# A change to a kernel

A Trainium2 kernel in raw Bass. Each change is traced through the code before it is run; then its result is given, and at the end why.

## The inputs

From the reference program:

~~~python
kernel_name = 'mk_seq_preln_d1_jaxref_r4_6bef95'
~~~

The reference program's inputs, by name, type and shape:

~~~text
L0_attn_x: float32 [16, 512, 256]
L0_attn_Wq: float32 [256, 256]
L0_attn_bq: float32 [256]
L0_attn_Wk: float32 [256, 256]
L0_attn_bk: float32 [256]
L0_attn_Wv: float32 [256, 256]
L0_attn_bv: float32 [256]
L0_attn_Wo: float32 [256, 256]
L0_attn_bo: float32 [256]
L0_attn_J_attn: float32 [16, 16, 16]
L0_attn_lambda_attn: float32 []
L0_ffn_ln_scale: float32 [256]
L0_ffn_ln_bias: float32 [256]
L0_ffn_gate_w: float32 [8, 256]
L0_ffn_Wg: float32 [8, 256, 512]
L0_ffn_Wu: float32 [8, 256, 512]
L0_ffn_Wd: float32 [8, 512, 256]
L0_ffn_sWg: float32 [256, 512]
L0_ffn_sWu: float32 [256, 512]
L0_ffn_sWd: float32 [512, 256]
~~~

## The kernel

This version passes the check below. Parts that the changes do not touch are left out, as marked.

~~~python
import concourse.bass as bass
from concourse import mybir
from contextlib import ExitStack
F32 = mybir.dt.float32
F32R = mybir.dt.float32r
BF16 = mybir.dt.bfloat16
I32 = mybir.dt.int32
ALU = mybir.AluOpType
ACT = mybir.ActivationFunctionType
AX = mybir.AxisListType
P = 128
NB, S, D = 16, 512, 256
H, HD = 16, 16
KT = D // P
TT = S // P
NT = NB * TT
HG = 4
G = H // HG
PG = P // HD
NE, INTER = 8, 512
IT = INTER // P
EPS = 1e-5
MASK = -1e30
LOWEST = -3e38
NSLOT = 2 * NT + NE - 1
ZR = 3
EARLY = 4
LEAD = 8
STEPS = G * TT
STRIP = 2 * HD
PART_PAIRS = ((0, 0), (0, 1), (1, 0))
SPLIT_STEPS = (3, 5, 8, 9, 11, 12)
PROLOGUE, TAIL = -1, NB
BEYOND = 1 << 14
XW = D + 16
class Batch:
# ... lines 37 to 39 left out
        self.par = off % 2
        self.quad = off % 4
        self.fixed = isinstance(i, int)
    def plus(self, k):
        return Batch(self.i, self.off + k, self.pace)
    def half(self):
        return self.off // 2 if self.fixed else self.i * (self.pace // 2) + self.off // 2
    def at_least(self, n):
        return (not self.fixed) or self.off >= n
    def at_most(self, n):
        return (not self.fixed) or self.off <= n
def over_batches(eng, batch):
    for b in range(PROLOGUE, TAIL + 1):
        batch(Batch(0, b))
PIECES = [
# ... lines 55 to 71 left out
PER_BATCH = {"xt": 2, "k": 2, "q": 2, "qj": 2, "v": 2, "mt": G, "out": 2, "gt": 2, "lg": 1}
def piece_exists(b, rel):
    d = b.plus(rel)
    return d.at_least(0) and d.at_most(NB - 1)
def pieces_at(b, n, place):
    found = []
# ... lines 78 to 89 left out
def build(nc, x, wqT, bq, wkT, bk, wvT, bv, woT, bo, J, lam, lns, lnb, gwT, Wg, Wu, Wd, sWg, sWu, sWd, out):
    x_v = x.rearrange("b (t p) d -> b p t d", p=P)
    rec_d = nc.dram_tensor("rec_d", [2, KT, PG, S], F32, kind="Internal").ap()
    whi_d = nc.dram_tensor("whi_d", [NE, P, 3, KT, S], F32, kind="Internal").ap()
    wlo_d = nc.dram_tensor("wlo_d", [NE, P, 3, KT, S], BF16, kind="Internal").ap()
    x1_d = nc.dram_tensor("x1_d", [NB, P, TT, D], F32, kind="Internal").ap()
    xs_d = nc.dram_tensor("xs_d", [NSLOT * P, XW], F32, kind="Internal").ap()
    top = ExitStack()
    with top:
        def sbt(ctx, name, shape, dt=F32):
            return ctx.enter_context(nc.sbuf_tensor(name, shape, dt))
        ident = sbt(top, "ident", [P, P])
        slot_e = sbt(top, "slot_e", [1, NSLOT], I32)
        xs_zeroed = top.enter_context(nc.semaphore("xs_zeroed"))
        with ExitStack() as mid:
# ... lines 105 to 111 left out
            with ExitStack() as c:
                attention_stage(nc, c, sbt, x_v, wqT, bq, wkT, bk, wvT, bv, woT, bo, J, lam,
                                rec_d, x1_d, xs_d, ident, ones, mv2, eps, xs_zeroed,
                                lns, lnb, gwT, gws, gwb, lgT, Wg, Wu, Wd, whi_d, wlo_d, (sWg, sWu, sWd), shared)
            pos = sbt(mid, "pos", [P, NT, 2], I32)
# ... lines 117 to 124 left out
def attention_stage(nc, ctx, sbt, x_v, wqT, bq, wkT, bk, wvT, bv, woT, bo, J, lam,
                    rec_d, x1_d, xs_d, ident, ones, mv2, eps, xs_zeroed,
                    lns, lnb, gwT, gws, gwb, lgT, Wg, Wu, Wd, whi_d, wlo_d, shared_weights, shared):
    def sb(name, shape, dt=F32):
        return sbt(ctx, name, shape, dt)
    def sem(name):
        return ctx.enter_context(nc.semaphore(name))
# ... lines 132 to 150 left out
    with nc.cleanup_on_exit(), ExitStack() as c1:
# ... lines 152 to 155 left out
        s_w = nc.alloc_semaphore("s_w")
        s_j = nc.alloc_semaphore("s_j")
        s_x = [nc.alloc_semaphore(f"s_x{r}") for r in range(EARLY)]
        s_kz = nc.alloc_semaphore("s_kz")
        s_jz = nc.alloc_semaphore("s_jz")
        s_id0 = nc.alloc_semaphore("s_id0")
        s_id = nc.alloc_semaphore("s_id")
        s_st = nc.alloc_semaphore("s_st")
        s_ag = nc.alloc_semaphore("s_ag")
        s_ep = nc.alloc_semaphore("s_ep")
        s_sq = nc.alloc_semaphore("s_sq")
        block = c1.enter_context(nc.Block())
        @block.sync
        def _(sp):
            for r in range(EARLY):
                sp.dma_start(xs1[:, r], x_v[r]).then_inc(s_x[r], 16)
            sp.wait_ge(s_w, 16 * 16)
            sp.wait_ge(s_j, 16 * H)
        @block.scalar
        def _(act):
            for t, src in ((wq, wqT), (wk, wkT), (wv, wvT), (wo, woT)):
                act.dma_start(t[:], src.rearrange("(k p) n -> p k n", p=P)).then_inc(s_w, 16)
            for g in range(2):
                for t, src in ((bq_c, bq), (bk_c, bk)):
                    act.dma_start(t[:, g:g + 1], src[g * P:(g + 1) * P].rearrange("(p o) -> p o", o=1)).then_inc(s_w, 16)
            act.dma_start(bv_b[:], bv.rearrange("(o n) -> o n", o=1).to_broadcast([P, D])).then_inc(s_w, 16)
            act.dma_start(bo_b[:], bo.rearrange("(o n) -> o n", o=1).to_broadcast([P, D])).then_inc(s_w, 16)
            act.dma_start(lam_b[:], lam.rearrange("(o n) -> o n", o=1).to_broadcast([P, 1])).then_inc(s_w, 16)
            act.dma_start(gw[:], gwT.rearrange("(k p) n -> p k n", p=P)).then_inc(s_w, 16)
            for k in range(KT):
                for t, src in ((sc, lns), (bi, lnb)):
                    act.dma_start(t[:, k:k + 1], src[k * P:(k + 1) * P].rearrange("(p o) -> p o", o=1)).then_inc(s_w, 16)
            act.wait_ge(s_jz, 1)
            for h in range(H):
                r = (h % PG) * HD
                act.dma_start(jb[r:r + HD, h // PG, r:r + HD], J[h]).then_inc(s_j, 16)
            act.wait_ge(s_ep, 1)
            act.wait_ge(s_ag, EARLY * TT)
            nc.scalar.activation(rstd1[:, 0:EARLY * TT], mv1[:, 0:EARLY * TT, 1], ACT.Sqrt, bias=eps[:, 0:1]).then_inc(s_sq, 1)
        @block.gpsimd
        def _(pool):
            nc.gpsimd.memset(jb[:], 0.0).then_inc(s_jz, 1)
            nc.gpsimd.memset(zrows[:], 0.0).then_inc(s_id0, 1)
            nc.gpsimd.memset(ident[:], 0.0).then_inc(s_id0, 1)
            nc.gpsimd.memset(maskrow[:], 0.0).then_inc(s_id0, 1)
            nc.gpsimd.memset(ones[:], 1.0).then_inc(s_id0, 1)
            pool.wait_ge(s_id0, 4)
            nc.gpsimd.affine_select(out=ident[:], in_=ident[:], compare_op=ALU.not_equal, fill=1.0, base=0,
                                    pattern=[[-1, P]], channel_multiplier=1).then_inc(s_id, 1)
            own = maskrow[:, S - P:S]
            nc.gpsimd.affine_select(out=own, in_=own, compare_op=ALU.is_ge, fill=MASK, base=0,
                                    pattern=[[-1, P]], channel_multiplier=1).then_inc(s_id, 1)
            pool.wait_ge(s_id, 2)
            pool.wait_ge(s_jz, 1)
            nc.gpsimd.tensor_copy(ones_r[:], ones[:]).then_inc(s_kz, 1)
            nc.gpsimd.memset(gwp[:], 0.0).then_inc(s_kz, 1)
            pool.wait_ge(s_kz, 2)
            pool.wait_ge(s_w, 16 * 16)
            nc.gpsimd.tensor_scalar(bq_q[:], bq_c[:], 0.25, None, ALU.mult)
            for k in range(KT):
                nc.gpsimd.tensor_scalar(gws[:, k], gw[:, k], sc[:, k:k + 1], None, ALU.mult)
                nc.gpsimd.tensor_scalar(gwp[:, k, 0:NE], gw[:, k], sc[:, k:k + 1], None, ALU.mult)
                nc.gpsimd.tensor_scalar(gwb[:, k], gw[:, k], bi[:, k:k + 1], None, ALU.mult)
            pool.wait_ge(s_j, 16 * H)
            nc.gpsimd.tensor_scalar(jb[:], jb[:], lam_b[:, 0:1], None, ALU.mult).then_inc(s_id, 1)
        @block.vector
        def _(dve):
            nc.vector.memset(eps[:], EPS).then_inc(s_ep, 1)
            for r in range(EARLY):
                dve.wait_ge(s_x[r], 16)
                if r >= 2:
                    dve.wait_ge(s_ag, (r - 1) * TT)
                for t in range(TT):
                    nc.vector.bn_stats(st1[:, r % 2, t], xs1[:, r, t]).then_inc(s_st, 1)
                dve.wait_ge(s_st, (r + 1) * TT)
                for t in range(TT):
                    nc.vector.bn_aggr(mv1[:, r * TT + t], st1[:, r % 2, t]).then_inc(s_ag, 1)
            dve.wait_ge(s_sq, 1)
            nc.vector.reciprocal(rstd1[:, 0:EARLY * TT], rstd1[:, 0:EARLY * TT])
    ks = sb("ks", [P, 2, G, S])
    qs = sb("qs", [P, 2, G, S])
    xn = sb("xn", [P, TT, D])
    xT = sb("xT", [P, 2, KT, S], F32R)
    wkp = sb("wkp", [P, 2, KT, D], F32R)
    wqp = sb("wqp", [P, 2, KT, D], F32R)
    wvp = sb("wvp", [P, 2, KT, D], F32R)
    k_lin = sb("k_lin", [P, 2, S])
    k_tan = sb("k_tan", [P, 2, S])
    q_lin = sb("q_lin", [P, 2, S])
    q_tan = sb("q_tan", [P, 2, S])
    q_mix = sb("q_mix", [P, 2, S])
    vt = sb("vt", [P, 2, TT, H, 2 * HD])
    probs = sb("probs", [P, 2, HG, S])
    mx = sb("mx", [P, 2, TT, HG])
    nm = sb("nm", [P, TT, P], F32R)
    mT = sb("mT", [P, 2, S], F32R)
    osb = sb("osb", [P, 2, S])
    o_val = sb("o_val", [P, KT, S])
    o_rec = sb("o_rec", [P, KT, STRIP])
    o_inv = sb("o_inv", [P, KT, S])
    onT = sb("onT", [P, KT, S])
    x1T = sb("x1T", [P, KT, S])
    xres = sb("xres", [P, TT, D])
    st2 = sb("st2", [P, TT, 6])
    mvs = sb("mvs", [P, TT, 2])
    pace = sb("pace", [1, 2])
    w_st = sb("w_st", [P, 3, S])
    w_sh = sb("w_sh", [P, 3, S], F32R)
    w_sl = sb("w_sl", [P, 3, S], BF16)
    ps_rows = [ctx.enter_context(nc.psum_tensor(f"ps_rows{r}", [P, S], F32)) for r in range(3)]
    ps_cols = [ctx.enter_context(nc.psum_tensor(f"ps_cols{r}", [P, S], F32)) for r in range(3)]
    ps_o = ctx.enter_context(nc.psum_tensor("ps_o", [P, S], F32))
    ps_m = ctx.enter_context(nc.psum_tensor("ps_m", [P, S], F32))
    rows_ready = sem("rows_ready")
    max_done = sem("max_done")
    nm_ready = sem("nm_ready")
    nmh_ready = sem("nmh_ready")
    cols_ready = sem("cols_ready")
    exp_done = sem("exp_done")
    sel_done = sem("sel_done")
    pv_done = sem("pv_done")
    o_taken = sem("o_taken")
    ready = {k: sem(k + "_ready") for k in PER_BATCH}
    taken = {k: sem(k + "_taken") for k in PER_BATCH}
    x_loaded = sem("x_loaded")
    xt_hi = sem("xt_hi")
    w_parts = sem("w_parts")
    xn_ready = sem("xn_ready")
    xres_loaded = sem("xres_loaded")
    xres_ready = sem("xres_ready")
    k_lin_done = sem("k_lin_done")
    k_tan_done = sem("k_tan_done")
    q_lin_done = sem("q_lin_done")
    q_tan_done = sem("q_tan_done")
    k_in = [sem(f"k_in{r}") for r in range(2)]
    q_in = [sem(f"q_in{r}") for r in range(2)]
    o_moved = [sem(f"o_moved{g}") for g in range(G)]
    rec_ready = sem("rec_ready")
    rec_out = sem("rec_out")
    spread = sem("spread")
    o_ready = sem("o_ready")
    w_in = sem("wp_in")
    w_split = sem("wp_split")
    w_out = sem("wp_out")
    shared_in = sem("shared_in")
    shared_split = sem("shared_split")
    x1_stored = [sem(f"x1_stored{r}") for r in range(2)]
    st2_ready = sem("st2_ready")
    mvs_ready = sem("mvs_ready")
    const_ready = sem("const_ready")
    ring_loaded = [sem(f"ring_loaded{r}") for r in range(4)]
    st1_ready = sem("st1_ready")
    mv1_ready = sem("mv1_ready")
    root1 = sem("root1")
    rstd1_ready = sem("rstd1_ready")
    ring = [probs[:, r // 2, r % 2 * 2:r % 2 * 2 + 2].rearrange("p h s -> p (h s)").rearrange("p (t d) -> p t d", t=TT)
            for r in range(4)]
    shared_st = [t[:].rearrange("p a s -> p (a s)") for t in (osb, o_val, o_inv)]
    def count(kind, j, b):
        return b.v * PER_BATCH[kind] + j + 1
    def unit(b, n):
        m = n + LEAD
        return b.plus(m // STEPS), (m % STEPS) // TT, TT - 1 - m % TT
    def row_no(g, it, h):
        return (g * TT + TT - 1 - it) * HG + h
    def col_no(n, s, e):
        return n * HG + 2 * s + e
    def bank_of(u):
        return 1 if u == STEPS * HG - 1 else u % 3
    def first_rows(d, u):
        return d.off == 0 and u < STEPS * HG // 2
    def row_bank(d, u):
        return (*ps_rows, *ps_cols)[u % 6] if first_rows(d, u) else ps_rows[bank_of(u)]
    def last_use(u):
        w = u - 1
        while bank_of(w % (STEPS * HG)) != bank_of(u):
            w -= 1
        return w
    block = ctx.enter_context(nc.Block())
    @block.tensor
    def _(pe):
        def piece(b, n, place):
            for kind, j, d, before in pieces_at(b, n, place):
                if before:
                    pe.wait_ge(taken[before[0]], count(*before))
                if kind == "xt":
                    pe.wait_ge(xn_ready, d.v + 1)
                    for t in range(TT):
                        mm = nc.tensor.transpose(ps_m[:, t * P:(t + 1) * P], xn[:, t, j * P:(j + 1) * P], ident[:])
                elif kind in ("k", "q"):
                    pe.wait_ge(taken["xt"], count("xt", 1, d))
                    w = wkp if kind == "k" else wqp
                    if d.off == 0:
                        pe.wait_ge(w_parts, 2 if kind == "k" else 4)
                    for at, (wp, xp) in enumerate(PART_PAIRS):
                        for k in range(KT):
                            mm = nc.tensor.matmul(ps_m[:], w[:, wp, k, j * P:(j + 1) * P], xT[:, xp, k],
                                                  start=at == 0 and k == 0, stop=at == 2 and k == KT - 1)
                elif kind == "qj":
                    pe.wait_ge(q_tan_done, count("q", j, d))
                    mm = nc.tensor.matmul(ps_m[:], jb[:, j], q_tan[:, j], start=True, stop=True)
                elif kind == "v":
                    if d.off == 0:
                        pe.wait_ge(w_parts, 6)
                    for tt in range(2):
                        t = 2 * j + tt
                        for at, (wp, xp) in enumerate(PART_PAIRS):
                            for k in range(KT):
                                mm = nc.tensor.matmul(ps_m[:, tt * D:(tt + 1) * D], xT[:, xp, k, t * P:(t + 1) * P], wvp[:, wp, k],
                                                      start=at == 0 and k == 0, stop=at == 2 and k == KT - 1)
                elif kind == "mt":
                    pe.wait_ge(nm_ready, d.v * G + j + 1)
                    for t in range(TT):
# ... lines 369 to 387 left out
        def half(b, n, s):
            HEADS = STEPS * HG
            d, g, it = unit(b, n)
            gc, jt = n // TT, n % TT
            has_rows = d.at_least(0) and d.at_most(NB - 1)
            has_cols = b.at_least(0) and b.at_most(NB - 1)
            if has_rows and first_rows(d, row_no(g, it, 0)):
                if s == 1:
# ... lines 396 to 440 left out
        def fill(bank, n):
            for _ in range(n):
                nc.tensor.matmul(bank[:], ones_r[:], wkp[:, 0].rearrange("p k n -> p (k n)"), start=True, stop=True)
        def pv(b, n):
# ... lines 445 to 450 left out
            for h in range(HG):
                mm = nc.tensor.matmul(ps_o[2 * HD * h:2 * HD * (h + 1), jt * P:S], vt[:, b.par, jt, g * HG + h],
                                      probs[:, n % 2, h, jt * P:S], start=jt == 0, stop=jt == TT - 1)
            mm.then_inc(pv_done, 1)
        def batch(b):
            att = b.at_least(0) and b.at_most(NB - 1)
            for n in range(STEPS):
                if b.fixed and b.off == PROLOGUE and n == 8:
# ... lines 459 to 472 left out
        over_batches(pe, batch)
    @block.scalar
    def _(act):
        def piece(b, n, place):
            for kind, j, d, _ in pieces_at(b, n, place):
                if kind == "xt":
                    act.wait_ge(ready[kind], count(kind, j, d))
                    nc.scalar.activation(xT[:, 0, j], ps_m[:], ACT.Copy).then_inc(xt_hi, 1)
                elif kind == "k":
                    act.wait_ge(ready[kind], count(kind, j, d))
                    if d.at_least(1):
                        act.wait_ge(k_in[j], d.v * 64)
                    nc.scalar.activation(k_lin[:, j], ps_m[:], ACT.Identity, bias=bk_c[:, j:j + 1]).then_inc(k_lin_done, 1)
                    nc.scalar.activation(k_tan[:, j], ps_m[:], ACT.Tanh, bias=bk_c[:, j:j + 1]).then_inc(k_tan_done, 1)
                    act.wait_ge(k_lin_done, count(kind, j, d))
                    act.wait_ge(k_tan_done, count(kind, j, d))
                    act.nop(nofuse=True).then_inc(taken[kind], 1)
                elif kind == "q":
                    act.wait_ge(ready[kind], count(kind, j, d))
                    if d.at_least(1):
                        act.wait_ge(q_in[j], d.v * 64)
                        act.wait_ge(ready["qj"], d.v * 2 + j - 1)
                    nc.scalar.activation(q_lin[:, j], ps_m[:], ACT.Identity, scale=0.25, bias=bq_q[:, j:j + 1]).then_inc(q_lin_done, 1)
                    nc.scalar.activation(q_tan[:, j], ps_m[:], ACT.Tanh, bias=bq_c[:, j:j + 1]).then_inc(q_tan_done, 1)
                    act.wait_ge(q_lin_done, count(kind, j, d))
                    act.wait_ge(q_tan_done, count(kind, j, d))
                    act.nop(nofuse=True).then_inc(taken[kind], 1)
                elif kind == "qj":
                    act.wait_ge(ready[kind], count(kind, j, d))
                    nc.scalar.activation(q_mix[:, j], ps_m[:], ACT.Copy).then_inc(taken[kind], 1)
                elif kind == "mt":
                    act.wait_ge(ready[kind], count(kind, j, d))
                    nc.scalar.activation(mT[:, j % 2], ps_m[:], ACT.Copy).then_inc(taken[kind], 1)
                elif kind == "gt":
                    act.wait_ge(ready[kind], count(kind, j, d))
                    nc.scalar.activation(x1T[:, j], ps_m[:], ACT.Copy).then_inc(taken[kind], 1)
        def exps(b, n, s):
            g, jt = n // TT, n % TT
            act.wait_ge(cols_ready, (b.v * STEPS + n) * 2 + s + 1)
            if s == 0 and not (b.fixed and b.off == 0 and n < 2):
                act.wait_ge(pv_done, b.v * STEPS + n - 1)
            for e in range(2):
                nc.scalar.activation(probs[:, n % 2, 2 * (1 - s) + e, jt * P:S], ps_cols[bank_of(col_no(n, s, e))][:, jt * P:S],
                                     ACT.Exp).then_inc(exp_done, 1)
        def o_copy(b, g):
            act.wait_ge(pv_done, b.v * STEPS + (g + 1) * TT)
            if b.off == 0 and g == 0:
                act.wait_ge(shared_split, 6)
            if g >= 2:
                act.wait_ge(o_moved[g - 2], (b.v + 1) * 32)
            elif b.at_least(1):
                act.wait_ge(o_moved[g + 2], b.v * 32)
            nc.scalar.activation(osb[:, g % 2], ps_o[:], ACT.Copy).then_inc(o_taken, 1)
        def batch(b):
            att = b.at_least(0) and b.at_most(NB - 1)
            for n in range(STEPS):
                if b.fixed and b.off == PROLOGUE and n == 14:
                    act.wait_ge(mv1_ready, NB - EARLY)
                    nc.scalar.activation(rstd1[:, EARLY * TT:], mv1[:, EARLY * TT:, 1], ACT.Sqrt, bias=eps[:, 0:1]).then_inc(root1, 1)
                if att:
                    exps(b, n, 0)
                piece(b, n, 0)
                if att:
                    exps(b, n, 1)
                if n % TT == 0:
                    if n > 0 and att:
                        o_copy(b, n // TT - 1)
                    if n == 0 and b.at_least(1):
                        o_copy(b.plus(-1), G - 1)
                piece(b, n, 1)
        over_batches(act, batch)
    @block.vector
    def _(dve):
        def layer_norm(d):
            dve.wait_ge(x_loaded, (d.v + 1) * 16)
            for t in range(TT):
                if d.fixed:
                    m, r = mv1[:, d.off * TT + t, 0:1], rstd1[:, d.off * TT + t:d.off * TT + t + 1]
                else:
                    m = mv1[:, bass.ds(d.v * TT + t, 1), 0]
                    r = rstd1[:, bass.ds(d.v * TT + t, 1)]
                ts = nc.vector.tensor_scalar(xn[:, t], xn[:, t], m, r, ALU.subtract, ALU.mult)
            ts.then_inc(xn_ready, 1)
        def maximum(b, n, s):
            d, g, it = unit(b, n)
            if not (d.at_least(0) and d.at_most(NB - 1)):
                return
            gb = g % 2
            dve.wait_ge(rows_ready, d.v * (STEPS * 2) + row_no(g, it, 2 * s) // 2 + 1)
            dve.nop(nofuse=True)
            for e in range(2):
                h = 2 * s + e
                bank = row_bank(d, row_no(g, it, h))[:, 0:(it + 1) * P]
                nc.vector.tensor_tensor_reduce(out=bank, in0=bank, in1=maskrow[:, (TT - 1 - it) * P:S], scale=1.0,
                                               scalar=LOWEST, op0=ALU.add, op1=ALU.max, accum_out=mx[:, gb, it, h:h + 1])\
                    .then_inc(max_done, 1)
            if it == 0 and s == 1:
                dve.wait_ge(max_done, d.v * (STEPS * HG) + (g + 1) * TT * HG)
                if g > 0 or d.at_least(1):
                    dve.wait_ge(ready["mt"], d.v * G + g)
                pair = nm[:].rearrange("p t (h c) -> p t h c", c=STRIP)
                nc.vector.tensor_scalar(pair[:, :, :, 0], mx[:, gb], -1.0, None, ALU.mult).then_inc(nmh_ready, 1)
                dve.wait_ge(nmh_ready, d.v * G + g + 1)
                nc.vector.scalar_tensor_tensor(out=pair[:, :, :, 1], in0=mx[:, gb], scalar=-1.0,
                                               in1=pair[:, :, :, 0].bitcast(F32), op0=ALU.mult, op1=ALU.subtract)\
                    .then_inc(nm_ready, 1)
        def piece(b, n, place):
            for kind, j, d, _ in pieces_at(b, n, place):
                if kind == "xt":
                    dve.wait_ge(xt_hi, count(kind, j, d))
                    nc.vector.tensor_tensor(xT[:, 1, j], ps_m[:], xT[:, 0, j].bitcast(F32), ALU.subtract).then_inc(taken[kind], 1)
                    continue
                if kind in ("k", "q", "qj", "mt", "gt"):
                    continue
                dve.wait_ge(ready[kind], count(kind, j, d))
                if kind == "v":
                    for tt in range(2):
                        a = nc.vector.tensor_tensor(
                            vt[:, d.par, 2 * j + tt, :, 0::2],
                            ps_m[:, tt * D:(tt + 1) * D].rearrange("p (h e) -> p h e", h=H),
                            bv_b[:].rearrange("p (h e) -> p h e", h=H), ALU.add)
                    a.then_inc(taken[kind], 1)
                elif kind == "lg":
                    nc.vector.tensor_copy(lgT[:, d.off] if d.fixed else lgT[:, bass.ds(d.v, 1)].rearrange("p o t -> p (o t)"),
                                          ps_m[:, 0:P]).then_inc(taken[kind], 1)
                elif kind == "out":
                    dve.wait_ge(xres_ready, d.v + 1)
                    x1 = xres[:, 2 * j:2 * j + 2]
                    nc.vector.tensor_tensor(x1, ps_m[:].rearrange("p (t e) -> p t e", t=2), x1, ALU.add)\
                        .then_inc(taken[kind], 1)
        def invert(d, k):
            for g in (2 * k, 2 * k + 1):
                dve.wait_ge(o_moved[g], (d.v + 1) * 32)
            nc.vector.reciprocal(o_rec[:, k], o_rec[:, k]).then_inc(rec_ready, 1)
        def normalize(d, k):
            dve.wait_ge(spread, (d.v * KT + k + 1) * 16)
            if d.at_least(1):
                dve.wait_ge(ready["out"], d.v * 2)
            nc.vector.tensor_tensor(onT[:, k], o_val[:, k], o_inv[:, k], ALU.mult).then_inc(o_ready, 1)
        def statistics(d, t):
            if t == 0 or t == 2:
                dve.wait_ge(taken["out"], count("out", t // 2, d))
            nc.vector.bn_stats(st2[:, t], xres[:, t]).then_inc(st2_ready, 1)
            if t == TT - 1:
                dve.wait_ge(st2_ready, (d.v + 1) * TT)
                nc.vector.tensor_copy(pace_v[:], eps[0:1])
                for k in range(TT):
                    s_ = nc.vector.bn_aggr(mvs[:, k], st2[:, k])
                s_.then_inc(mvs_ready, 1)
                dve.wait_ge(mvs_ready, d.v + 1)
                at = d.v * TT
                nc.vector.tensor_copy(mv2[:, at:at + TT] if d.fixed else mv2[:, bass.ds(at, TT)], mvs[:])
        def statistics1(k):
            dve.wait_ge(ring_loaded[k % 4], (k // 4 + 1) * 16)
            if k >= 2:
                dve.wait_ge(mv1_ready, k - 1)
            for t in range(TT):
                nc.vector.bn_stats(st1[:, k % 2, t], ring[k % 4][:, t]).then_inc(st1_ready, 1)
            dve.wait_ge(st1_ready, (k + 1) * TT)
            for t in range(TT):
                a = nc.vector.bn_aggr(mv1[:, (EARLY + k) * TT + t], st1[:, k % 2, t])
            a.then_inc(mv1_ready, 1)
        def batch(b):
            for n in range(STEPS):
                if b.fixed and b.off == PROLOGUE and n < NB - EARLY:
                    statistics1(n)
                if b.fixed and b.off == 0 and n == 0:
                    dve.wait_ge(root1, 1)
                    nc.vector.reciprocal(rstd1[:, EARLY * TT:], rstd1[:, EARLY * TT:]).then_inc(rstd1_ready, 1)
                    dve.wait_ge(rstd1_ready, 1)
                maximum(b, n, 0)
                piece(b, n, 0)
                maximum(b, n, 1)
                piece(b, n, 1)
                if piece_exists(b, -1):
                    if n == 1:
                        invert(b.plus(-1), 1)
                    if n == 5:
                        normalize(b.plus(-1), 1)
                if b.at_least(0) and b.at_most(NB - 1):
                    if n == 9:
                        invert(b, 0)
                    if n == 13:
                        normalize(b, 0)
                if 11 <= n < 11 + TT and piece_exists(b, -1):
                    statistics(b.plus(-1), n - 11)
                if n == 9 and b.plus(2).at_most(NB - 1):
                    layer_norm(b.plus(2))
        layer_norm(Batch(0, 0))
        nc.vector.memset(nm[:].bitcast(F32), 0.0).then_inc(const_ready, 1)
        nc.vector.memset(vt[:, :, :, :, 1::2], 1.0).then_inc(const_ready, 1)
        over_batches(dve, batch)
    @block.gpsimd
    def _(pool):
        def select(b, n):
            jt = n % TT
            pool.wait_ge(exp_done, (b.v * STEPS + n + 1) * HG)
            nc.gpsimd.tensor_tensor(pace[:, n % 2:n % 2 + 1], eps[0:1], eps[0:1], ALU.add)
            blk = probs[:, n % 2, :, jt * P:(jt + 1) * P]
            nc.gpsimd.affine_select(out=blk, in_=blk, compare_op=ALU.is_ge, fill=0.0, base=0,
                                    pattern=[[0, HG], [1, P]], channel_multiplier=-1).then_inc(sel_done, 1)
        def split(b, c):
            m, half = c // 2, slice(c % 2 * D, (c % 2 + 1) * D)
            if c == 0:
                pool.wait_ge(w_in, (b.v + 1) * 64)
                if b.at_least(1):
                    pool.nop(nofuse=True)
                    pool.wait_ge(w_out, b.v * 32)
                pool.nop(nofuse=True)
            nc.gpsimd.tensor_copy(w_sh[:, m, half], w_st[:, m, half]).then_inc(w_split, 1)
            pool.wait_ge(w_split, b.v * 12 + c * 2 + 1)
            nc.gpsimd.tensor_tensor(w_sl[:, m, half], w_st[:, m, half], w_sh[:, m, half].bitcast(F32), ALU.subtract)\
                .then_inc(w_split, 1)
        def batch(b):
            att = b.at_least(0) and b.at_most(NB - 1)
            for n in range(STEPS):
                if att:
                    select(b, n)
                    if n in SPLIT_STEPS:
                        split(b, SPLIT_STEPS.index(n))
                if n == 6 and piece_exists(b, -1):
                    d = b.plus(-1)
                    pool.wait_ge(xres_loaded, (d.v + 1) * 16)
                    nc.gpsimd.tensor_tensor(xres[:], xres[:], bo_b[:].unsqueeze(1).to_broadcast([P, TT, D]), ALU.add)\
                        .then_inc(xres_ready, 1)
        for at, (parts, whole) in enumerate(((wkp, wk), (wqp, wq), (wvp, wv))):
            nc.gpsimd.tensor_copy(parts[:, 0], whole[:]).then_inc(w_parts, 1)
            pool.wait_ge(w_parts, at * 2 + 1)
            nc.gpsimd.tensor_tensor(parts[:, 1], whole[:], parts[:, 0].bitcast(F32), ALU.subtract).then_inc(w_parts, 1)
        pool.wait_ge(shared_in, 3 * 16)
        for m in range(3):
            nc.gpsimd.tensor_copy(shared[m][:, 0], shared_st[m]).then_inc(shared_split, 1)
        pool.wait_ge(shared_split, 3)
        for m in range(3):
            nc.gpsimd.tensor_tensor(shared[m][:, 1], shared_st[m], shared[m][:, 0].bitcast(F32), ALU.subtract).then_inc(shared_split, 1)
        over_batches(pool, batch)
    @block.sync
    def _(sp):
        assert NSLOT == (NB - 1) * ZR * ZR
        xs_z = xs_d.rearrange("(a p s) d -> a p (s d)", p=P, s=ZR)
        def to_stack(d, j, stack, c, tile, done, loaded):
            if j == 0 and d.at_least(2):
                sp.wait_ge(cols_ready, (d.v - 1) * STEPS * 2)
                sp.nop(nofuse=True)
            sp.wait_ge(*done)
            sp.nop(nofuse=True)
            for half in range(2):
                sp.dma_start(stack[c:P:2, d.par, 2 * j + half], tile[half * (P // 2):(half + 1) * (P // 2), j]).then_inc(loaded[j], 16)
        def move_o(d, g):
            sp.wait_ge(o_taken, d.v * G + g + 1)
            sp.nop(nofuse=True)
            if d.at_least(1):
                sp.wait_ge(o_ready, (d.v - 1) * KT + g // 2 + 1)
                sp.nop(nofuse=True)
            half = slice(P // 2 * (g % 2), P // 2 * (g % 2 + 1))
            sp.dma_start(o_rec[half, g // 2], osb[1:P:STRIP, g % 2].rearrange("h (c t) -> h c t", t=STRIP)).then_inc(o_moved[g], 16)
            sp.dma_start(o_val[half, g // 2], osb[0:P:2, g % 2]).then_inc(o_moved[g], 16)
        def store_rec(d, k):
            sp.wait_ge(rec_ready, d.v * KT + k + 1)
            sp.nop(nofuse=True)
            sp.dma_start(rec_d[d.par, k].rearrange("h (c t) -> (h c) t", t=STRIP), o_rec[:, k]).then_inc(rec_out, 16)
        def spread_rec(d, k):
            sp.wait_ge(rec_out, (d.v * KT + k + 1) * 16)
            sp.nop(nofuse=True)
            sp.dma_start(o_inv[:, k], rec_d[d.par, k].unsqueeze(1).to_broadcast([PG, HD, S])).then_inc(spread, 16)
        def x_of(view, d):
            return view[d.off] if d.fixed else view[bass.ds(d.v, 1)].rearrange("o p t e -> (o p) t e")
        def load_part(b):
            ex, k = b.half(), b.par
            if b.at_least(1):
                sp.wait_ge(w_split, b.v * 12)
                sp.nop(nofuse=True)
            for at, (src, rows, cols) in enumerate(((Wg, k, slice(0, S)), (Wu, k, slice(0, S)), (Wd, 2 * k, slice(0, D)), (Wd, 2 * k + 1, slice(D, S)))):
                rows = slice(rows * P, (rows + 1) * P)
                one = src[ex, rows] if b.fixed else src[bass.ds(ex, 1), rows].rearrange("o p n -> (o p) n")
                sp.dma_start(w_st[:, min(at, 2), cols], one).then_inc(w_in, 16)
        def store_part(b):
            ex, k = b.half(), b.par
            sp.wait_ge(w_split, (b.v + 1) * 12)
            sp.nop(nofuse=True)
            for dest, src in ((whi_d, w_sh[:].bitcast(F32)), (wlo_d, w_sl[:])):
                one = dest[ex, :, :, k] if b.fixed else dest[bass.ds(ex, 1), :, :, k].rearrange("o p m n -> (o p) m n")
                sp.dma_start(one, src).then_inc(w_out, 16)
        def batch(b):
            for n in range(STEPS):
                if b.at_least(0) and b.at_most(NB - 1):
                    if n == 1:
                        load_part(b)
                    if n == 14:
                        store_part(b)
                if b.fixed and b.off == PROLOGUE and n < NB - EARLY - 4:
                    sp.wait_ge(st1_ready, (n + 1) * TT)
                    sp.dma_start(ring[n % 4], x_v[EARLY + 4 + n]).then_inc(ring_loaded[n % 4], 16)
                if n == 3 and b.plus(2).at_most(NB - 1):
                    sp.wait_ge(ready["xt"], (b.v + 2) * 2)
                    sp.nop(nofuse=True)
                    sp.dma_start(xn[:], x_of(x_v, b.plus(2))).then_inc(x_loaded, 16)
                if n % TT == 0 and n > 0 and b.at_least(0) and b.at_most(NB - 1):
                    move_o(b, n // TT - 1)
                if n == 0 and b.at_least(1):
                    move_o(b.plus(-1), G - 1)
                if piece_exists(b, -1):
                    if n == 2:
                        store_rec(b.plus(-1), 1)
                    if n == 3:
                        spread_rec(b.plus(-1), 1)
                if b.at_least(0) and b.at_most(NB - 1):
                    if n == 10:
                        store_rec(b, 0)
                    if n == 11:
                        spread_rec(b, 0)
                for place in range(2):
                    for kind, j, d, _ in pieces_at(b, n, place):
                        if kind == "k":
                            to_stack(d, j, ks, 0, k_lin, (k_lin_done, count(kind, j, d)), k_in)
                            to_stack(d, j, ks, 1, k_tan, (k_tan_done, count(kind, j, d)), k_in)
                        elif kind == "q":
                            to_stack(d, j, qs, 0, q_lin, (q_lin_done, count(kind, j, d)), q_in)
                        elif kind == "qj":
                            to_stack(d, j, qs, 1, q_mix, (taken[kind], count(kind, j, d)), q_in)
                        elif kind == "out":
                            sp.wait_ge(taken["out"], count("out", j, d))
                            sp.nop(nofuse=True)
                            sp.dma_start(x_of(x1_d, d)[:, 2 * j:2 * j + 2], xres[:, 2 * j:2 * j + 2]).then_inc(x1_stored[j], 16)
                if n in (9, 10, 11) and b.at_least(0) and b.at_most(NB - 2):
                    at = b.v * ZR + n - 9
                    dest = xs_z[at] if b.fixed else xs_z[bass.ds(at, 1)].rearrange("o p n -> (o p) n")
                    sp.dma_start(dest, zrows[:]).then_inc(xs_zeroed, 16)
                if n == 15 and b.at_least(0) and b.at_most(NB - 1):
                    if b.at_least(1):
                        sp.wait_ge(x1_stored[0], b.v * 16)
                        sp.nop(nofuse=True)
                        sp.wait_ge(x1_stored[1], b.v * 16)
                        sp.nop(nofuse=True)
                        sp.wait_ge(st2_ready, b.v * TT)
                        sp.nop(nofuse=True)
                        sp.wait_ge(ready["gt"], b.v * 2)
                        sp.nop(nofuse=True)
# ... lines 811 to 822 left out
class SharedExpert:
    def __init__(self, nc, ctx, sbt, tag, base, count, weights, x1_d, out, ident, mv2, rstd2):
        def sb(name, shape, dt=F32):
            return sbt(ctx, name + tag, shape, dt)
        def sem(name):
            return ctx.enter_context(nc.semaphore(name + tag))
# ... lines 829 to 840 left out
        self.ps_t = [ctx.enter_context(nc.psum_tensor(f"ps_t{r}" + tag, [P, S], F32)) for r in range(2)]
        self.ps_g = [ctx.enter_context(nc.psum_tensor(f"ps_g{r}" + tag, [P, S], F32)) for r in range(2)]
        self.ps_u = [ctx.enter_context(nc.psum_tensor(f"ps_u{r}" + tag, [P, S], F32)) for r in range(2)]
        self.ps_y = [ctx.enter_context(nc.psum_tensor(f"ps_y{r}" + tag, [P, 2, D], F32)) for r in range(2)]
# ... lines 845 to 859 left out
    def has(self, s):
        return s.at_least(0) and s.at_most(self.count - 1)
    def batch_of(self, view, s):
        return view[self.base + s.off] if s.fixed else view[bass.ds(s.v + self.base, 1)].rearrange("o p t d -> (o p) t d")
# ... lines 864 to 1016 left out
def front_stage(nc, ctx, sbt, shared, x1_d, out, xs_d, ident, ones, mv2, eps, rstd2, nmr, place, lgT, gws, gwb, pos, slot_e):
    FIRST, RING, AHEAD, RANK_AT, ROWS_AT = NB, 8, 4, 2, 4
    def sb(name, shape, dt=F32):
        return sbt(ctx, name, shape, dt)
    def sem(name):
        return nc.alloc_semaphore(name)
# ... lines 1023 to 1070 left out
    def own(t):
        return t % 3 == 2
    ACT_TILES = [t for t in range(NT) if not own(t)]
    def tiles_of(s, i):
        at = (s.off - ROWS_AT) * IT + i
        return ACT_TILES[at:at + 1] if s.off >= ROWS_AT else []
    def formed(t):
        return 2 * sum(1 for u in range(t + 1) if not own(u)), 2 * sum(1 for u in range(t + 1) if own(u))
    @block.sync
    def _(sp):
        def load_rows(bt):
            if bt >= AHEAD:
                by_act, by_pool = formed((bt - AHEAD + 1) * TT - 1)
                sp.wait_ge(normed, by_act)
                sp.wait_ge(pool_normed, by_pool)
            sp.dma_start(xw[:, bt % AHEAD], x1_d[bt]).then_inc(xw_loaded[bt % AHEAD], 16)
        se.load_in(sp, Batch(0, 0))
        se.load_in(sp, Batch(0, 1))
        se.load(sp, Batch(0, 0))
        se.load(sp, Batch(0, 1))
        se.load_in(sp, Batch(0, 2))
        for bt in range(AHEAD):
            load_rows(bt)
        loaded = AHEAD
        for s in range(FIRST + 1):
            if s >= 1:
                se.load_in(sp, Batch(0, s + 2))
            while loaded < NB and (loaded - AHEAD + 1) * TT <= (s - ROWS_AT) * 6:
                load_rows(loaded)
                loaded += 1
            se.store(sp, Batch(0, s - 1))
            if s >= 1:
                se.load(sp, Batch(0, s + 1))
        for bt in range(loaded, NB):
            load_rows(bt)
        for r in range(2):
            sp.wait_ge(se.y_stored[r], (FIRST + 1 - r) // 2 * 32)
    @block.tensor
    def _(pe):
        for c, w in enumerate((gws, gwb)):
            for k in range(KT):
                mm = nc.tensor.matmul(ps_s[:, c], ones[:], w[:, k], start=k == 0, stop=k == KT - 1)
        mm.then_inc(sums_ready, 1)
        for bt in range(NB):
            mm = nc.tensor.transpose(ps_l[bt // 4][:, bt % 4], lgT[:, bt], ident[:])
        mm.then_inc(turned, 1)
        def ranks():
            pe.wait_ge(chosen, 1)
            pe.wait_ge(lower_ready, 1)
            nc.tensor.matmul(ps_r.rearrange("p t e -> p (t e)"), lower[:], rank[:].rearrange("p t e -> p (t e)"), start=True, stop=True)
            nc.tensor.matmul(ps_n.rearrange("p t e -> p (t e)"), ones[:], rank[:].rearrange("p t e -> p (t e)"), start=True, stop=True)\
                .then_inc(ranked, 1)
        def ranks_taken():
            pe.wait_ge(rank_taken, 1)
        se.transposes(pe, Batch(0, 0))
        for s in range(FIRST + 1):
            if s == RANK_AT:
                se.tensor_round(pe, Batch(0, s), ranks, ranks_taken)
            else:
                se.tensor_round(pe, Batch(0, s))
    @block.scalar
    def _(act):
        def norm_rows(s, i):
            for t in tiles_of(s, i):
                bt, q = t // TT, t % RING
                act.wait_ge(xw_loaded[bt % AHEAD], (bt // AHEAD + 1) * 16)
                if t == 0:
                    act.wait_ge(cleared, RING)
                if t >= RING:
                    act.wait_ge(scattered[q], t // RING * 32)
                nc.scalar.activation(row[q][:, :, 0:D], xw[:, bt % AHEAD, t % TT].unsqueeze(1).to_broadcast([P, 2, D]), ACT.Identity,
                                     bias=nmr[:, t:t + 1], scale=rstd2[:, t:t + 1]).then_inc(normed, 1)
                nc.scalar.activation(row[q][:, :, D:D + 2], place[:, t], ACT.Copy).then_inc(normed, 1)
        nc.scalar.activation(rstd2[:], mv2[:, :, 1], ACT.Sqrt, bias=eps[:, 0:1]).then_inc(root, 1)
        act.wait_ge(v3_ready, 1)
        nc.scalar.activation(rr[:], v3[:], ACT.Sqrt, bias=eps[:, 0:1]).then_inc(root, 1)
        se.copies(act, Batch(0, 0))
        for s in range(FIRST + 1):
            se.scalar_round(act, Batch(0, s), norm_rows)
            if s == 0:
                act.wait_ge(exp_in, 1)
                nc.scalar.activation(prob[:], a[:], ACT.Exp).then_inc(exp_out, 1)
    @block.gpsimd
    def _(pool):
        nc.gpsimd.memset(lower[:], 1.0).then_inc(filled, 1)
        for q in range(RING):
            nc.gpsimd.memset(row[q][:, :, D:XW], 0.0).then_inc(cleared, 1)
        pool.wait_ge(filled, 1)
        nc.gpsimd.affine_select(out=lower[:], in_=lower[:], compare_op=ALU.is_gt, fill=0.0, base=0,
                                pattern=[[1, P]], channel_multiplier=-1).then_inc(lower_ready, 1)
        nc.gpsimd.iota(desc[:], pattern=[[-1, NE]], base=NE, channel_multiplier=0,
                       allow_small_or_imprecise_dtypes=True).then_inc(iotas, 1)
        nc.gpsimd.iota(place[:, :, :, 0], pattern=[[P, NT], [0, 2]], base=-BEYOND, channel_multiplier=1,
                       allow_small_or_imprecise_dtypes=True).then_inc(iotas, 1)
        nc.gpsimd.iota(start[:], pattern=[[P, NSLOT]], base=0, channel_multiplier=0,
                       allow_small_or_imprecise_dtypes=True).then_inc(iotas, 1)
        pool.wait_ge(pos_ready, 2)
        for t in range(NT):
            q = t % RING
            if own(t):
                bt = t // TT
                pool.wait_ge(xw_loaded[bt % AHEAD], (bt // AHEAD + 1) * 16)
                if t >= RING:
                    pool.wait_ge(scattered[q], t // RING * 32)
                nc.gpsimd.tensor_scalar(row[q][:, :, 0:D], xw[:, bt % AHEAD, t % TT].unsqueeze(1).to_broadcast([P, 2, D]),
                                        rstd2[:, t:t + 1], nmr[:, t:t + 1], ALU.mult, ALU.add).then_inc(pool_normed, 1)
                nc.gpsimd.tensor_copy(row[q][:, :, D:D + 2], place[:, t]).then_inc(pool_normed, 1)
            pool.wait_ge(normed, formed(t)[0])
            pool.wait_ge(pool_normed, formed(t)[1])
            for r in range(2):
                nc.gpsimd.indirect_dma_start(xs_d[:, :], bass.IndirectOffsetOnAxis(ap=pos[:, t, r:r + 1], axis=0),
                                             row[q][:, r], None).then_inc(scattered[q], 16)
        for q in range(RING):
            pool.wait_ge(scattered[q], (NT - q + RING - 1) // RING * 32)
    @block.vector
    def _(dve):
# ... lines 1187 to 1198 left out
        def over_e(ap):
            return ap.unsqueeze(2).to_broadcast([P, NT, NE])
        def over_t(ap):
            return ap.unsqueeze(1).to_broadcast([P, NT, NE])
        def tt(o, x, y, op):
            return nc.vector.tensor_tensor(o, x, y, op)
# ... lines 1205 to 1280 left out
        for r in range(2):
# ... lines 1282 to 1285 left out
            beside()
        then(tt(cmp_[:], start[:].unsqueeze(2).to_broadcast([1, NSLOT, NE]),
                incl[0:1].unsqueeze(1).to_broadcast([1, NSLOT, NE]), ALU.is_ge))
        beside()
        then(nc.vector.tensor_reduce(cnt[:], cmp_[:], AX.X, ALU.add))
# ... lines 1291 to 1293 left out
def expert_stage(nc, ctx, sbt, whi_d, wlo_d, xs_d, out, ident, slot_e):
    def sb(name, shape, dt=F32):
        return sbt(ctx, name, shape, dt)
    def sem(name):
        return ctx.enter_context(nc.semaphore(name))
    GU = KT * INTER
# ... lines 1300 to 1302 left out
    to = sb("to", [P, 4, 1], I32)
# ... lines 1304 to 1313 left out
    ps_x = ctx.enter_context(nc.psum_tensor("ps_x", [P, KT, P], F32))
    ps_g = ctx.enter_context(nc.psum_tensor("ps_ge", [P, INTER], F32))
    ps_u = ctx.enter_context(nc.psum_tensor("ps_ue", [P, INTER], F32))
    ps_h = ctx.enter_context(nc.psum_tensor("ps_h", [P, IT, P], F32))
    ps_y = [ctx.enter_context(nc.psum_tensor(f"ps_ye{r}", [P, D], F32)) for r in range(2)]
# ... lines 1319 to 1349 left out
    def exists(s):
        return s.at_least(0) and s.at_most(NSLOT - 1)
    def rows_of(view, s):
        return view[s.off] if s.fixed else view[bass.ds(s.v, 1)].rearrange("o p d -> (o p) d")
    @block.sync
    def _(sp):
        for e in range(NE):
            for m in range(3):
                sp.dma_start(w_hi[:, e, m].bitcast(F32), whi_d[e, :, m].rearrange("p k n -> p (k n)")).then_inc(w_loaded, 16)
                sp.dma_start(w_lo[:, e, m], wlo_d[e, :, m].rearrange("p k n -> p (k n)")).then_inc(w_loaded, 16)
                sp.wait_ge(w_loaded, (e * 3 + m + 1) * 32)
                sp.nop(nofuse=True).then_inc(w_ready, 1)
    @block.gpsimd
    def _(pool):
        for r in range(2):
            pool.dma_start(xr[:, r], xs_v[r]).then_inc(x_loaded[r], 16)
        def step(s):
            if exists(s) and s.at_most(NSLOT - 3):
                pool.wait_ge(tx_ready, s.v + 1)
                pool.nop(nofuse=True)
                pool.wait_ge(to_ready, s.v + 1)
                pool.nop(nofuse=True)
                pool.wait_ge(share_ready, s.v + 1)
                pool.nop(nofuse=True)
                pool.dma_start(xr[:, s.par], rows_of(xs_v, s.plus(2))).then_inc(x_loaded[s.par], 16)
            if exists(s.plus(-2)):
                d = s.plus(-2)
                pool.wait_ge(y_taken, d.v + 1)
                pool.nop(nofuse=True)
                if d.at_least(1):
                    before = d.plus(-1)
                    pool.wait_ge(y_stored[before.par], (before.half() + 1) * 16)
                    pool.nop(nofuse=True)
                nc.gpsimd.indirect_dma_start(out_v, bass.IndirectOffsetOnAxis(ap=to[:, d.quad], axis=0), y[:, d.par], None,
                                             bounds_check=NT * P - 1, oob_is_err=False, compute_op=ALU.add)\
                    .then_inc(y_stored[d.par], 16)
        over_slots(pool, step)
        for r in range(2):
            pool.wait_ge(y_stored[r], (NSLOT + 1 - r) // 2 * 16)
    @block.tensor
    def _(pe):
        def expert(s):
            at = slot_e[0:1, s.off:s.off + 1] if s.fixed else slot_e[0:1, bass.ds(s.v, 1)]
            return pe.value_load(at, min_val=0, max_val=NE - 1)
# ... lines 1394 to 1436 left out
        def step(s):
# ... lines 1438 to 1444 left out
            if exists(s.plus(-2)):
                down(s.plus(-2), e_down)
            if s.at_most(NSLOT - 2):
                turn_rows(s.plus(1))
            if exists(s):
# ... lines 1450 to 1453 left out
    def _(act):
        def take_rows(s):
            act.wait_ge(tx_ready, s.v + 1)
            if s.at_least(2):
                act.wait_ge(u_ready, s.v - 1)
            nc.scalar.activation(x_hi[:, s.par], ps_x[:], ACT.Copy).then_inc(xh_ready, 1)
            act.wait_ge(xh_ready, s.v + 1)
            nc.scalar.activation(x_bf[:, s.par], x_hi[:, s.par].bitcast(F32), ACT.Copy).then_inc(xb_ready, 1)
        def step(s):
            if exists(s):
                act.wait_ge(g_ready, s.v + 1)
                if s.at_least(2):
                    act.wait_ge(h_ready, s.v - 1)
                nc.scalar.activation(sg[:, s.par], ps_g[:], ACT.Silu).then_inc(sg_ready, 1)
            if exists(s.plus(-1)):
                d = s.plus(-1)
                act.wait_ge(th_ready, d.v + 1)
                if d.at_least(2):
                    act.wait_ge(y_ready, d.v - 1)
                nc.scalar.activation(h_hi[:, d.par], ps_h[:], ACT.Copy).then_inc(hh_ready, 1)
                act.wait_ge(hh_ready, d.v + 1)
                nc.scalar.activation(h_bf[:, d.par], h_hi[:, d.par].bitcast(F32), ACT.Copy).then_inc(hb_ready, 1)
            if s.at_most(NSLOT - 2):
                take_rows(s.plus(1))
        take_rows(Batch(0, 0))
        over_slots(act, step)
    @block.vector
    def _(dve):
        def take_rows(s):
            dve.wait_ge(xh_ready, s.v + 1)
            if s.at_least(2):
                dve.wait_ge(u_ready, s.v - 1)
            nc.vector.tensor_tensor(x_lo[:, s.par], ps_x[:], x_hi[:, s.par].bitcast(F32), ALU.subtract).then_inc(xl_ready, 1)
        def step(s):
            if exists(s.plus(-1)):
                d = s.plus(-1)
                dve.wait_ge(hh_ready, d.v + 1)
                if d.at_least(2):
                    dve.wait_ge(y_ready, d.v - 1)
                nc.vector.tensor_tensor(h_lo[:, d.par], ps_h[:], h_hi[:, d.par].bitcast(F32), ALU.subtract).then_inc(hl_ready, 1)
            if exists(s.plus(-2)):
                d = s.plus(-2)
                dve.wait_ge(y_ready, d.v + 1)
                if d.at_least(2):
                    dve.wait_ge(y_stored[d.par], d.half() * 16)
                dve.wait_ge(share_ready, d.v + 1)
                dve.nop(nofuse=True)
                nc.vector.tensor_scalar(y[:, d.par], ps_y[d.par][:], share[:, d.quad], None, ALU.mult).then_inc(y_taken, 1)
            if s.at_most(NSLOT - 2):
                take_rows(s.plus(1))
            if exists(s):
                dve.wait_ge(u_ready, s.v + 1)
                dve.wait_ge(sg_ready, s.v + 1)
                if s.at_least(2):
                    dve.wait_ge(th_ready, s.v - 1)
                nc.vector.tensor_tensor(h[:, s.par], sg[:, s.par], ps_u[:], ALU.mult).then_inc(h_ready, 1)
            if s.at_most(NSLOT - 2):
                destination(s.plus(1))
        def destination(s):
            if s.at_least(4):
                dve.wait_ge(y_stored[s.par], s.half() * 16 - 16)
            nc.vector.tensor_copy(share[:, s.quad], xr[:, s.par, D + 1:D + 2]).then_inc(share_ready, 1)
            nc.vector.tensor_scalar(to[:, s.quad], xr[:, s.par, D:D + 1], float(BEYOND), None, ALU.add).then_inc(to_ready, 1)
        take_rows(Batch(0, 0))
        destination(Batch(0, 0))
        over_slots(dve, step)
def kernel(**inputs):
# ... lines 1521 to 1530 left out
    for name in ins:
# ... lines 1532 to 1538 left out
        args.append(nc.dram_tensor(f"in_{name}_dram", a.shape, _mybir.dt.from_np(a.dtype), kind="ExternalInput").ap())
    args.append(nc.dram_tensor("out_0_dram", (NB, S, D), F32, kind="ExternalOutput").ap())
# ... lines 1541 to 1544 left out
~~~

## The check

Each version is built for the chip and then run in the instruction-level simulator with its race detector on. The run must end, and the outputs must be finite and agree with the reference within bounds. A version can fail by a data race, a semaphore race, a deadlock, NaN or inf, wrong values, a read of memory that it has not written, or a refusal by the build. The simulator fills memory that was never written with NaN and refuses most reads of bytes that still belong to an earlier tile.

## Change 1, to the kernel above

~~~diff
--- before.py
+++ after.py
@@ -292,7 +292,7 @@
     o_moved = [sem(f"o_moved{g}") for g in range(G)]
     rec_ready = sem("rec_ready")
     rec_out = sem("rec_out")
-    spread = sem("spread")
+    spread = [sem(f"spread{k}") for k in range(KT)]
     o_ready = sem("o_ready")
     w_in = sem("wp_in")
     w_split = sem("wp_split")
@@ -543,16 +543,17 @@
         over_batches(act, batch)
     @block.vector
     def _(dve):
-        def layer_norm(d):
+        def layer_norm(d, tiles):
             dve.wait_ge(x_loaded, (d.v + 1) * 16)
-            for t in range(TT):
+            for t in tiles:
                 if d.fixed:
                     m, r = mv1[:, d.off * TT + t, 0:1], rstd1[:, d.off * TT + t:d.off * TT + t + 1]
                 else:
                     m = mv1[:, bass.ds(d.v * TT + t, 1), 0]
                     r = rstd1[:, bass.ds(d.v * TT + t, 1)]
                 ts = nc.vector.tensor_scalar(xn[:, t], xn[:, t], m, r, ALU.subtract, ALU.mult)
-            ts.then_inc(xn_ready, 1)
+            if t == TT - 1:
+                ts.then_inc(xn_ready, 1)
         def maximum(b, n, s):
             d, g, it = unit(b, n)
             if not (d.at_least(0) and d.at_most(NB - 1)):
@@ -605,7 +606,7 @@
                 dve.wait_ge(o_moved[g], (d.v + 1) * 32)
             nc.vector.reciprocal(o_rec[:, k], o_rec[:, k]).then_inc(rec_ready, 1)
         def normalize(d, k):
-            dve.wait_ge(spread, (d.v * KT + k + 1) * 16)
+            dve.wait_ge(spread[k], (d.v + 1) * 16)
             if d.at_least(1):
                 dve.wait_ge(ready["out"], d.v * 2)
             nc.vector.tensor_tensor(onT[:, k], o_val[:, k], o_inv[:, k], ALU.mult).then_inc(o_ready, 1)
@@ -647,18 +648,18 @@
                 if piece_exists(b, -1):
                     if n == 1:
                         invert(b.plus(-1), 1)
+                    if n == 3:
+                        normalize(b.plus(-1), 0)
                     if n == 5:
                         normalize(b.plus(-1), 1)
                 if b.at_least(0) and b.at_most(NB - 1):
                     if n == 9:
                         invert(b, 0)
-                    if n == 13:
-                        normalize(b, 0)
                 if 11 <= n < 11 + TT and piece_exists(b, -1):
                     statistics(b.plus(-1), n - 11)
-                if n == 9 and b.plus(2).at_most(NB - 1):
-                    layer_norm(b.plus(2))
-        layer_norm(Batch(0, 0))
+                if n in (6, 7) and b.plus(2).at_most(NB - 1):
+                    layer_norm(b.plus(2), range(TT)[2 * (n - 6):2 * (n - 5)])
+        layer_norm(Batch(0, 0), range(TT))
         nc.vector.memset(nm[:].bitcast(F32), 0.0).then_inc(const_ready, 1)
         nc.vector.memset(vt[:, :, :, :, 1::2], 1.0).then_inc(const_ready, 1)
         over_batches(dve, batch)
@@ -734,7 +735,7 @@
         def spread_rec(d, k):
             sp.wait_ge(rec_out, (d.v * KT + k + 1) * 16)
             sp.nop(nofuse=True)
-            sp.dma_start(o_inv[:, k], rec_d[d.par, k].unsqueeze(1).to_broadcast([PG, HD, S])).then_inc(spread, 16)
+            sp.dma_start(o_inv[:, k], rec_d[d.par, k].unsqueeze(1).to_broadcast([PG, HD, S])).then_inc(spread[k], 16)
         def x_of(view, d):
             return view[d.off] if d.fixed else view[bass.ds(d.v, 1)].rearrange("o p t e -> (o p) t e")
         def load_part(b):
~~~

### Trace

1. The diff, hunk by hunk.
 - `spread` becomes a list of KT = 2 semaphores, `spread0` and `spread1`.
 - `layer_norm(d, tiles)` handles a subset of tiles of `xn`. `xn_ready` rises only in the call that ends at t == TT-1.
 - `normalize` waits on `spread[k]` for `(d.v + 1) * 16`. It touches `o_val`, `o_inv` and `onT`.
 - `normalize(b, 0)` at step 13 is replaced by `normalize(b.plus(-1), 0)` at step 3 of the next batch.
 - `layer_norm(b.plus(2))` at step 9 is split over steps 6 and 7. The opening call passes all four tiles.
 - `spread_rec` increments `spread[k]`.

2. Semaphore counts for `spread[k]`. `spread_rec(d, k)` runs once per (d, k) and adds 16. For d=0, k=0 the wait is 16; for d=7 it is 128; for d=15 it is 256. With d=7, eight DMAs on `spread[0]` give 128. Can a later DMA fill the count? `spread_rec(8, 0)` is issued after `rec_out`, which follows `rec_ready` from `invert(8, 0)` on the vector queue at batch 8, step 9. That is behind `normalize(7, 0)` at batch 8, step 3, which has already waited for 128. The Trainium skill's DMA page warns that two DMAs in flight on one semaphore can satisfy each other's waits. Here each semaphore has one in flight.

3. Was the split needed? `spread_rec(d, 0)` is issued at batch d, step 11, and `spread_rec(d, 1)` at batch d+1, step 3, around the time of the moved `normalize(d, 0)`. One shared count could have mixed them; two semaphores do not. `rec_out` remains shared. `store_rec(d, 0)` is at step 10 and `spread_rec(d, 0)` waits `(2d+1)*16` at step 11, before `store_rec(d, 1)` is issued, so that count has one contributor at a time.

4. Trips of the moved `normalize`. At b=0, `piece_exists(b, -1)` tests d=-1 and is false. At b=1 it handles d=0, at b=8 d=7, and at b=16 (TAIL) d=15, since 15 <= NB-1. All 16 batches are normalised for k=0, and k=1 already runs this way at step 5. The increments of `o_ready` keep the order (d,0), (d,1): numbers 2d+1 and 2d+2.

5. Can the stack move overwrite `o_val[:, 0]` or `o_rec[:, 0]` before the later read? `move_o(b, 0)` is at sync step 4 and waits `o_ready >= (b-1)*2 + 1`. For b=1 that is 1, the increment of `normalize(0, 0)`. For b=8 it is 15, that of `normalize(7, 0)`. `move_o(b, 1)` at step 8 waits for the same value. The read of `o_val` and `o_inv` is complete before the DMA is issued. `o_rec[:, 0]` was last read by `store_rec(b-1, 0)`, whose completion preceded `spread_rec(b-1, 0)`.

6. Can `spread_rec(b, 0)` overwrite `o_inv[:, 0]` early? Its chain is `rec_out` from `store_rec(b, 0)`, which waits on `rec_ready` from `invert(b, 0)`. That waits for `o_moved[0]`, whose DMAs were issued only after `o_ready` of `normalize(b-1, 0)`. `rec_d[par, 0]` is rewritten two batches later, behind the same chain. Closed by the `o_ready` wait in `move_o`.

7. `onT[:, 0]`. The write for d waits `ready["out"]` for d*2, the completion of both output pieces of d-1. At d=7 that is 14. The tensor engine's own wait before the `out` product lies in left-out lines. The printed lines give `normalize(d, 1)` at step 5 and `statistics` waiting on `taken["out"]` at step 11. A product over both k needs the k=1 half from step 5 already, so having k=0 at step 3 adds no later producer. `normalize(d, 0)` still comes before `normalize(d, 1)`.

8. Does the later increment close a cycle? Sync at step 4 of batch b now needs vector step 3 of batch b. Vector step 3 needs rows and pieces up to step 3 and `spread[0]` from sync step 11 of batch b-1. Sync step 4 already waits `o_taken`, an ACT copy behind `pv_done` of the first four column steps. Sync step 3 does not wait for `normalize(b-1, 0)`. The stack DMAs for step-4 pieces are issued after `move_o`, but nothing in vector steps 0 to 3 asks for them by the printed code. No cycle is found.

9. `layer_norm` slices. `range(TT)[2 * (n - 6):2 * (n - 5)]` is [0,1] at n=6 and [2,3] at n=7. At n=6 the last t is 1, so there is no increment. At n=7 t is 3 and `xn_ready` rises by one. The opening call with `range(TT)` ends at t=3 and makes it 1. For d=1 the value becomes 2 at prologue step 7, matching the `d.v + 1` wait of the transposes. The last d is 15, at b=13. The Trainium skill's PSUM page says the VectorE queue is strict FIFO, and its VectorE page has each unheld op followed by a drain. The tile-3 increment comes after tiles 0 and 1 on the vector queue.

10. The data of `xn`. Both calls wait `x_loaded >= (d.v + 1) * 16`. The load for d=b+2 is issued at sync step 3 of batch b after `ready["xt"] >= (b.v + 2) * 2`, so the transposes of b+1 have read `xn`. The next load needs the transposes of b+2, which need `xn_ready` from step 7, so no increment of `x_loaded` races the second wait.

11. Could the wait at vector step 6 deadlock? It needs sync step 3, which needs the transposes of b+1. Their place is in the left-out `PIECES`. LEAD = 8 puts the first rows of batch b+1 at step 8 of batch b, and those rows need `k`, `q` and `qj` of b+1, which need the transposes, plus stack DMAs that follow sync step 3. So the transposes must lie several pieces before step 8. The wait stands after the pieces of step 6, so vector pieces 0 to 6 are not held up. Only a placement at step 7 or later could hang, and the chain of transposes, products, activations and DMAs leaves little room for it.

12. Prologue trip. At b=-1 vector step 6 handles d=1. Sync step 3 waits `st1_ready` for 16, given by `statistics1(3)` at vector step 3, then `ready["xt"]` for 2. `statistics1(7)` needs the ring load of sync step 3, issued before the `xn` load. `statistics1(0)` to `statistics1(6)` precede the new wait; `statistics1(7)`, at vector step 7, and the later ones follow it. Statistics for d=1 lie in the EARLY part of `mv1` and `rstd1`, finished in the first block. For d=4, at b=2, `rstd1` was finished at b=0, step 0 with `rstd1_ready`.

13. New names and space. The stage has about 67 semaphores plus one, against the 256 on the core, of which some are reserved. No buffer grows. Operands keep their shapes, and `r` and `m` stay [P, 1] fp32. No other printed use of `spread` as a single semaphore remains.

14. Weighing. No fault is found. The riskiest new access is the read of `o_val[:, 0]` at step 3 of the next batch, against `move_o(b, 0)` at step 4. It is closed by `sp.wait_ge(o_ready, (d.v - 1) * KT + g // 2 + 1)`. The remaining doubt is the hidden piece schedule behind the earlier `x_loaded` wait. The forecast is a pass.

Verdict before the run: it passes the check (chance of passing: 88 in 100).

### Result

The version passed the check.

## Why change 1 passed

A near version failed with a semaphore race:

~~~text
SemaphoreRace: DVE (I-11206) waits for semaphore $148 spread >= 16, which can be met by SP (I-15348) (incremented it to 16) and also by SP (I-15389) (incremented it to 32): on hardware the wait may pass after either.
~~~

From that version to this one:

~~~diff
--- before.py
+++ after.py
@@ -293,5 +293,5 @@
     rec_ready = sem("rec_ready")
     rec_out = sem("rec_out")
-    spread = sem("spread")
+    spread = [sem(f"spread{k}") for k in range(KT)]
     o_ready = sem("o_ready")
     w_in = sem("wp_in")
@@ -607,5 +607,5 @@
             nc.vector.reciprocal(o_rec[:, k], o_rec[:, k]).then_inc(rec_ready, 1)
         def normalize(d, k):
-            dve.wait_ge(spread, (d.v * KT + k + 1) * 16)
+            dve.wait_ge(spread[k], (d.v + 1) * 16)
             if d.at_least(1):
                 dve.wait_ge(ready["out"], d.v * 2)
@@ -736,5 +736,5 @@
             sp.wait_ge(rec_out, (d.v * KT + k + 1) * 16)
             sp.nop(nofuse=True)
-            sp.dma_start(o_inv[:, k], rec_d[d.par, k].unsqueeze(1).to_broadcast([PG, HD, S])).then_inc(spread, 16)
+            sp.dma_start(o_inv[:, k], rec_d[d.par, k].unsqueeze(1).to_broadcast([PG, HD, S])).then_inc(spread[k], 16)
         def x_of(view, d):
             return view[d.off] if d.fixed else view[bass.ds(d.v, 1)].rearrange("o p t e -> (o p) t e")
~~~

The weak place is `normalize(d, 0)`, moved from step 13 of its own batch to step 3 of the next. `spread_rec(d, 1)` is also issued at sync step 3. It depends on `invert(d, 1)` at vector step 1, not on `normalize(d, 0)`.

With one `spread`, the wait of `normalize(0, 0)` for 16 can see both DMAs. The message says this: a DVE wait for `spread >= 16` can be met by the SP increment to 16 or the one to 32. Only `spread_rec` increments `spread`, and its first two calls on the sync queue are `spread_rec(0, 0)` at batch 0, step 11, and `spread_rec(0, 1)` at batch 1, step 3, so these are the two increments.

The rule comes from the message. The Trainium skill's DMA page gives the chip's reason: two DMAs in flight on one semaphore can fill each other's count before either has fully landed.

Before the move, `normalize(b, 0)` at step 13 stood ahead of `invert(b.plus(-1), 1)` at step 1 of the next batch on the vector queue, which kept the second DMA back.

Now `dve.wait_ge(spread[k], (d.v + 1) * 16)` counts only its own half. The next increment of `spread[0]` needs `invert(d+1, 0)` at step 9, behind `normalize(d, 0)`. Reuse of `o_val[:, 0]` is held by the `o_ready` wait in `move_o`, 1 for batch 1.

The trace in hindsight. The forecast was right. Steps 2 and 3 decided it: one DMA at a time on `spread[0]`, and the overlap of both halves on a shared count. Step 9 misstates the VectorE page: that page has a next op that is not held start before the pipe has emptied, so a drain after each unheld op is no ordering to rely on. The verdict does not rest on it. The counts come out again as 16, 128 and 256 for `spread[0]`, `o_ready` 1 and 15 in `move_o`, and 67 semaphores made with `sem(...)` in the printed lines of the stage before the split. Steps 7 and 11 rested partly on left-out lines, the wait before the `out` product and the places in `PIECES`; step 8 leaned on the hidden schedule too. The pass settles their doubts about a cycle and the earlier `x_loaded` wait for the simulator only; nothing was run on a chip.

To carry over. When a consumer is moved later past the point that releases another DMA on the same semaphore, check whether that DMA's increment is now ordered neither after the consumer's wait nor after the increments which that wait counts. With one semaphore per half, check that the next increment of each is still ordered behind the wait, or behind the increments that the wait counts.
